# A change to a kernel

A Trainium2 kernel in Tile. Each change is traced through the code before it is run; then its result is given, and at the end why.

## The inputs

From the reference program:

~~~python
kernel_name = 'mk_macaron_d1_jaxref_r4_37a46c'
_drawn_inputs = setup_inputs
def setup_inputs(seed: int=0):
    np.random.seed(seed)
    _w = jnp.asarray
    def _L0_attn_setup():
        import jax, jax.numpy as jnp
        import numpy as np
        H = 16
        def _split_heads(t):
            B, N, D = t.shape
            return t.reshape(B, N, H, D // H).transpose(0, 2, 1, 3)
        key = jax.random.key(seed)
        ks = jax.random.split(key, 9)
        B, N, D = (4, 1024, 256)
        mk = lambda k, shape: jax.random.normal(k, shape, dtype=jnp.float32) * 0.02
        return {'x': jax.random.normal(ks[0], (B, N, D), dtype=jnp.float32), 'Wq': mk(ks[1], (D, D)), 'bq': mk(ks[2], (D,)), 'Wk': mk(ks[3], (D, D)), 'bk': mk(ks[4], (D,)), 'Wv': mk(ks[5], (D, D)), 'bv': mk(ks[6], (D,)), 'Wo': mk(ks[7], (D, D)), 'bo': mk(ks[8], (D,))}
    _L0_attn_in = _L0_attn_setup()
    def _L0_ffn_setup():
        import jax, jax.numpy as jnp
        import numpy as np
        E = 8
        K = 2
        CF = 1.25
        key = jax.random.key(seed)
        kx, kr, kg, ku, kd = jax.random.split(key, 5)
        D, F = (256, 1024)
        x = jax.random.normal(kx, (4, 512, D), dtype=jnp.float32)
        router_w = 0.02 * jax.random.normal(kr, (E, D), dtype=jnp.float32)
        wg = jax.random.normal(kg, (E, D, F), dtype=jnp.float32) / np.sqrt(D)
        wu = jax.random.normal(ku, (E, D, F), dtype=jnp.float32) / np.sqrt(D)
        wd = jax.random.normal(kd, (E, F, D), dtype=jnp.float32) / np.sqrt(F)
        return {'x': x, 'router_w': router_w, 'wg': wg, 'wu': wu, 'wd': wd}
    _L0_ffn_in = _L0_ffn_setup()
    _d = {'L0_attn_x': _L0_attn_in['x'], 'L0_attn_Wq': _L0_attn_in['Wq'], 'L0_attn_bq': _L0_attn_in['bq'], 'L0_attn_Wk': _L0_attn_in['Wk'], 'L0_attn_bk': _L0_attn_in['bk'], 'L0_attn_Wv': _L0_attn_in['Wv'], 'L0_attn_bv': _L0_attn_in['bv'], 'L0_attn_Wo': _L0_attn_in['Wo'], 'L0_attn_bo': _L0_attn_in['bo'], 'L0_ffn_router_w': _L0_ffn_in['router_w'], 'L0_ffn_wg': _L0_ffn_in['wg'], 'L0_ffn_wu': _L0_ffn_in['wu'], 'L0_ffn_wd': _L0_ffn_in['wd']}
    _x0 = _d['L0_attn_x']
    _d['L0_attn_x'] = jax.random.normal(jax.random.fold_in(jax.random.key(seed), 1), (4, 2048, 256), dtype=_x0.dtype)
    del _x0
    return _d
def setup_inputs(seed=0):
    import zlib
    import numpy as np
    out = dict(_drawn_inputs(seed))
    spreads = {}
    factors = {'L0_attn_Wq': 26.057,
     'L0_attn_bq': 200.0,
     'L0_attn_Wv': 8.0,
     'L0_attn_bv': 5.917,
     'L0_attn_Wo': 6.276}
    for name, (base, spread) in spreads.items():
        noise = np.random.default_rng([zlib.crc32(name.encode()), seed]).standard_normal(out[name].shape)
        drawn = base * np.exp(spread * noise) if base else spread * noise
        out[name] = jnp.asarray(drawn.astype(out[name].dtype))
    for name, factor in factors.items():
        out[name] = (out[name] * factor).astype(out[name].dtype)
    return out
~~~

## The kernel

This version passes the check below. Parts that the changes do not touch are left out, as marked.

~~~python
from contextlib import ExitStack
import concourse.bass as bass
import concourse.tile as tile
from concourse import mybir
from concourse.masks import make_identity
# ... lines 6 to 11 stand in the diff
AX = mybir.AxisListType
PSUM = bass.MemoryType.PSUM
DRAM = bass.MemoryType.DRAM
P = 128
H = 16
EPS = 1e-5
QSCALE = (16**0.5) ** (-0.25)
NOWHERE = 8191
# ... lines 20 to 35 left out
):
    nc = tc.nc
    B, N, D = x_in.shape
    E, _, F = wg.shape
    NJ = N // P
    T = B * NJ
    DC = D // P
    FC = F // P
    CAP = max(1, int(1.25 * B * N / E))
    ST = CAP // P
    CH = 4
    W = D + 2 * E
    const = ctx.enter_context(tc.tile_pool(name="const", bufs=1))
# ... lines 49 to 64 stand in the diff
    )
    heads = const.tile([P, P], F32, name="heads")
    nc.gpsimd.affine_select(
        out=heads, in_=ones, compare_op=ALU.is_ge, fill=0.0, base=0,
        pattern=[[-16, P // 16], [0, 16]], channel_multiplier=1,
    )
    nc.gpsimd.affine_select(
        out=heads, in_=heads, compare_op=ALU.is_ge, fill=0.0, base=15,
        pattern=[[16, P // 16], [0, 16]], channel_multiplier=-1,
# ... lines 74 to 103 stand in the diff
                ins.ins,
                other.ins.name,
                mybir.DependencyInfo(mybir.DependencyClass.Sync, mybir.DependencyReason.DATA),
                reason=why,
# ... lines 108 to 243 stand in the diff
    class RowList:
        def __init__(self, e, pool, ppool):
            self.e, self.pool, self.ppool = e, pool, ppool
            self.lo = {}
        def high(self):
            hi = self.pool.tile([P, T, HI], F16, tag="hi", name="hi", bufs=2)
            self.hv = self.pool.tile([P, T, 2, HI], F16, tag="hv", name="hv", bufs=2)
            shape = [P, T, HI]
            nc.vector.tensor_tensor(
# ... lines 253 to 262 stand in the diff
            shape = [P, TG, P]
            nc.vector.tensor_tensor(
                lo, spread(count.unsqueeze(1), shape),
                spread(slot_lo[:, self.e, g * TG : (g + 1) * TG].unsqueeze(2), shape), ALU.is_equal,
            )
            self.lo[g] = lo
        def products(self, g):
            lo = self.lo.pop(g)
            for t in range(g * TG, (g + 1) * TG):
                q = slice(t % Q * 32, t % Q * 32 + 32)
                nc.tensor.matmul(
                    self.ps[q, :], self.hv[:, t, :, :].rearrange("p k i -> p (k i)"), lo[:, t % TG, :],
                    start=(t < Q), stop=(t >= T - Q),
                )
        def end(self):
            sums = self.pool.tile([P, P], F32, tag="sums", name="sums", bufs=2)
            nc.scalar.copy(sums, self.ps)
            self.ps = self.ppool.tile([P, P], F32, tag="ix", name="ixT", bufs=1)
            nc.tensor.transpose(self.ps, sums, ident)
            ixf = self.pool.tile([P, HI], F32, tag="ixf", name="ixf", bufs=2)
            nc.vector.tensor_reduce(ixf, self.ps.rearrange("p (g i) -> p i g", i=HI), AX.X, ALU.add)
# ... lines 284 to 303 stand in the diff
            e, i0, n = chunks[k]
            got[k] = []
            for i in range(i0, i0 + n):
                r = pool.tile([P, W], F32, tag="r", name="r", bufs=14)
                nc.gpsimd.indirect_dma_start(
                    out=r, out_offset=None, in_=src[:, :],
                    in_offset=bass.IndirectOffsetOnAxis(ap=lists[e][:, i : i + 1], axis=0),
                )
                got[k].append(r)
# ... lines 313 to 316 left out
        def turn(k, c):
            if k >= len(chunks):
                return
            n = chunks[k][2]
            if c == 0:
                xTs[k] = pool.tile([P, DC, CH * P], F32, tag="xsT", name="xsT", bufs=2)
            ps = ppool.tile([P, CH * P], F32, tag="tr", name="tr", bufs=1)
# ... lines 324 to 331 stand in the diff
            first.low(g)
            first.products(g)
        lists[0] = first.end()
# ... lines 335 to 348 stand in the diff
                for f in range(FC):
                    fs = slice(f * P, (f + 1) * P)
                    pg = ppool.tile([P, CH * P], F32, tag="pg", name="pg", bufs=2)
# ... lines 352 to 365 left out
                    if f < CH:
                        blank(k + 1, f)
                    if f in (4, 6):
                        turn(k + 1, (f - 4) // 2)
                    if e + 1 < E:
# ... lines 371 to 389 stand in the diff
                    for f in range(FC):
                        nc.tensor.matmul(
                            po, hs[f][:, i * P : (i + 1) * P], wdt[:, f, :], start=(f == 0), stop=(f == FC - 1)
# ... lines 393 to 395 left out
                    ins = nc.gpsimd.indirect_dma_start(
                        out=dst[:, :],
                        out_offset=bass.IndirectOffsetOnAxis(ap=lists[e][:, i0 + i : i0 + i + 1], axis=0),
                        in_=eo, in_offset=None, compute_op=ALU.add,
                    )
                    tc.declare_no_dep(ins.ins, group=f"{name}{e}", reason="an expert's rows are distinct")
                    tc.add_to_no_dep_group(f"{name}{e}", ins.ins)
                    after(ins, sent[e - 1], "the rows' earlier sums")
# ... lines 404 to 410 stand in the diff
        wvx = const.tile([P, DC, D], F32, name="wvx")
        wox = const.tile([P, DC, W1], F32, name="wox")
        bqs = const.tile([P, D], F32, name="bqs")
        bvT = const.tile([P, DC], F32, name="bvT")
        boT = const.tile([P, DC], F32, name="boT")
        box = const.tile([P, W1], F32, name="box")
        mask = const.tile([P, P], F32, name="mask")
        nc.sync.dma_start(out=wqx[:, :, 0:D], in_=wq.rearrange("(c p) e -> p c e", p=P))
        nc.sync.dma_start(out=wvx, in_=wv.rearrange("(c p) e -> p c e", p=P))
        nc.sync.dma_start(out=wox[:, :, 0:D], in_=wo.rearrange("(c p) e -> p c e", p=P))
        nc.sync.dma_start(out=bqs, in_=bq.partition_broadcast(P))
# ... lines 422 to 436 stand in the diff
                    ps[:, c * D + k * P : c * D + (k + 1) * P], wox[:, k, c * P : (c + 1) * P], ident
# ... lines 438 to 444 stand in the diff
                    ps[:, k * E : (k + 1) * E], woT[:, c, k * P : (k + 1) * P], wqx[:, c, D:],
# ... lines 446 to 452 stand in the diff
            nc.tensor.matmul(ps[:, :E], bob, wqx[:, c, D:], start=(c == 0), stop=(c == DC - 1))
        nc.scalar.mul(box[:, D:], ps[:, :E], 1.0 / H)
# ... lines 455 to 467 stand in the diff
            nc.gpsimd.memset(r[:, :, D:], 1.0)
            ring.append(r)
        def stats(t, n):
            for i in range(t, t + n):
# ... lines 472 to 480 stand in the diff
                for c in range(DC):
                    nc.tensor.transpose(ps[:, k, c, :], xw[:, 2 * i + k, c * P : (c + 1) * P], ident)
            xT[i] = pool.tile([P, 2, DC, P], F32, tag="xT", name="xT", bufs=3)
            nc.scalar.copy(xT[i], ps)
        def project(i):
            qp[i] = ppool.tile([P, 2, 2 * D], F32, tag="qp", name="qp", bufs=1)
# ... lines 487 to 521 left out
            ps = ppool.tile([P, DC, 2, P], F32, tag="tr", name="trq", bufs=2)
# ... lines 523 to 529 left out
        def sums(i):
            b, first, last = i // PB, i % PB == 0, i % PB == PB - 1
# ... lines 532 to 540 left out
        parts = {}
# ... lines 542 to 550 left out
            ps = ppool.tile([P, DC, D], F32, tag="tr", name="trg", bufs=2)
# ... lines 552 to 557 left out
        def context_3(b):
            gT = parts[b]
            ps = ppool.tile([P, DC, D], F32, tag="tr", name="ctx", bufs=2)
# ... lines 561 to 567 left out
            for k in range(DC):
                nc.vector.scalar_tensor_tensor(
                    cxT[:, k, :], ps[:, k, 0:P], bvT[:, k : k + 1], mask, ALU.add, ALU.mult
                )
            parts[b] = cxT
        def context_4(b):
            cxT = parts.pop(b)
            ps = ppool.tile([P, 2, 2 * D], F32, tag="py", name="mops", bufs=1)
            for k in range(DC):
                nc.tensor.matmul(ps[:, k, 0:W1], cxT[:, k, :], wox[:, k, :], start=True, stop=True)
# ... lines 578 to 584 stand in the diff
                        ps[:, k, 0:W1], qT[i][:, c, k, :], mo[i // PB][:, c, :], start=(c == 0), stop=(c == DC - 1)
# ... lines 586 to 613 stand in the diff
                b3 = (i - 3) // PB - 1 if (i - 3) % PB == 0 else -1
# ... lines 615 to 621 stand in the diff
                if has(i):
                    turn_x(i)
                if has(i - 2):
                    share(i - 2)
                if has(i + 1):
# ... lines 627 to 632 left out
                if has(b3, B):
                    context_2(b3)
                if has(i - 1):
                    largest(i - 1)
                if has(i - 3):
                    turn_q(i - 3)
# ... lines 639 to 691 stand in the diff
]
_OUTS = [((4, 2048, 256), "float32")]
def kernel(**inputs):
# ... lines 695 to 701 left out
    for name in _INS:
        a = _np.ascontiguousarray(inputs[name])
        arrays[f"in_{name}_dram"] = a
        args.append(nc.dram_tensor(f"in_{name}_dram", a.shape, _mybir.dt.from_np(a.dtype), kind="ExternalInput").ap())
    for i, (shape, dtype) in enumerate(_OUTS):
        dt = _mybir.dt.from_np(_np.dtype(dtype))
        args.append(nc.dram_tensor(f"out_{i}_dram", shape, dt, kind="ExternalOutput").ap())
# ... lines 709 to 711 left out
    got = tuple(r.results[0][f"out_{i}_dram"] for i in range(len(_OUTS)))
    return got[0]
~~~

## The check

Each version is built for the chip and then run in the instruction-level simulator with its race detector on. The run must end, and the outputs must be finite and agree with the reference within bounds. A version can fail by a data race, a semaphore race, a deadlock, NaN or inf, wrong values, a read of memory that it has not written, or a refusal by the build. The simulator fills memory that was never written with NaN and refuses most reads of bytes that still belong to an earlier tile. Tile gives a tile its slot at its first write; tiles of one tag take their slots in the order in which the code first writes them, while other ready work may be reordered; a deadlock over slots is found when the kernel is built.

## Change 1, to the kernel above

~~~diff
--- before.py
+++ after.py
@@ -6,6 +6,7 @@
 from concourse._compat import with_exitstack
 F32 = mybir.dt.float32
 F16 = mybir.dt.float16
+I16 = mybir.dt.int16
 I32 = mybir.dt.int32
 AF = mybir.ActivationFunctionType
 ALU = mybir.AluOpType
@@ -49,16 +50,18 @@
     dram = ctx.enter_context(tc.tile_pool(name="dram", bufs=1, space=DRAM))
     rows = [dram.tile([B * N, W], F32, name=f"rows{k}") for k in range(2)]
     acc = dram.tile([B * N, D], F32, name="acc")
-    def of_batch(ap, b):
-        return ap[b * N : (b + 1) * N, :].rearrange("(p j) d -> p j d", p=P)
-    x_dram = [x_in[b].rearrange("(p j) d -> p j d", p=P) for b in range(B)]
-    out_dram = [out[b].rearrange("(p j) d -> p j d", p=P) for b in range(B)]
-    out_rows = out.rearrange("b n d -> (b n) d")
+    def tiles_of(ap):
+        return ap.rearrange("(t p) d -> p t d", p=P)
+    x_rows, out_rows = x_in.rearrange("b n d -> (b n) d"), out.rearrange("b n d -> (b n) d")
+    x_tiles, out_tiles, acc_tiles = tiles_of(x_rows), tiles_of(out_rows), tiles_of(acc)
     JL = NJ // 4
+    GT = T // (P // E)
     ident = const.tile([P, P], F32, name="ident")
     make_identity(nc, ident)
     ones = const.tile([P, P], F32, name="ones")
     nc.gpsimd.memset(ones, 1.0)
+    row_of_ones = const.tile([P, GT * P], F32, name="row_of_ones")
+    nc.gpsimd.memset(row_of_ones, 1.0)
     before = const.tile([P, P], F32, name="before")
     nc.gpsimd.affine_select(
         out=before, in_=ones, compare_op=ALU.is_gt, fill=0.0, base=0, pattern=[[1, P]], channel_multiplier=-1
@@ -74,30 +77,26 @@
     )
     rev = const.tile([P, E], F32, name="rev")
     nc.gpsimd.iota(rev, pattern=[[-1, E]], base=E, channel_multiplier=0, allow_small_or_imprecise_dtypes=True)
-    count = const.tile([P, P], F16, name="count")
-    nc.gpsimd.iota(count, pattern=[[1, P]], base=0, channel_multiplier=0, allow_small_or_imprecise_dtypes=True)
-    row_in = const.tile([P, B, NJ], F16, name="row_in")
-    nc.gpsimd.iota(
-        row_in, pattern=[[0, B], [1, NJ]], base=0, channel_multiplier=NJ, allow_small_or_imprecise_dtypes=True
-    )
-    row_of = const.tile([P, B, NJ], F16, name="row_of")
-    nc.gpsimd.iota(
-        row_of, pattern=[[N, B], [0, NJ]], base=0, channel_multiplier=0, allow_small_or_imprecise_dtypes=True
-    )
-    cont = const.tile([P, 2 * E * B, NJ], F32, name="cont")
-    nc.gpsimd.memset(cont, 1.0)
-    nc.gpsimd.memset(cont[:, :, 0:1], 0.0)
-    eps = const.tile([P, 1], F32, name="eps")
-    nc.gpsimd.memset(eps, EPS)
+    count = const.tile([P, P], I16, name="count")
+    nc.gpsimd.iota(count, pattern=[[1, P]], base=0, channel_multiplier=0)
+    row_in = const.tile([P, 1], F32, name="row_in")
+    nc.gpsimd.iota(row_in, pattern=[[0, 1]], base=0, channel_multiplier=1, allow_small_or_imprecise_dtypes=True)
+    row_of = const.tile([P, T], F16, name="row_of")
+    nc.gpsimd.iota(row_of, pattern=[[P, T]], base=0, channel_multiplier=0, allow_small_or_imprecise_dtypes=True)
+    group = const.tile([P, P], F16, name="group")
+    nc.gpsimd.tensor_copy(group, heads)
+    ahead = const.tile([P, P], F16, name="ahead")
+    nc.gpsimd.tensor_tensor(ahead, heads, before, ALU.mult)
+    minus_half = const.tile([P, 1], F32, name="minus_half")
+    nc.gpsimd.memset(minus_half, -0.5)
     wr = const.tile([E, D], F32, name="wr")
     nc.scalar.dma_start(out=wr, in_=router_w)
-    wrT = const.tile([P, DC, E], F32, name="wrT")
+    wrx = const.tile([P, DC, 32], F32, name="wrx")
     mv = const.tile([P, T, 2], F32, name="mv")
     rstd = const.tile([P, T], F32, name="rstd")
     shift = const.tile([P, T], F32, name="shift")
-    logits = const.tile([P, T, E], F32, name="logits")
-    slot_lo = const.tile([P, E, T], F16, name="slot_lo")
-    slot_hi = const.tile([P, E, T], F16, name="slot_hi")
+    slot_lo = const.tile([P, E, T], I16, name="slot_lo")
+    slot_hi = const.tile([P, E, T], I16, name="slot_hi")
     def after(ins, others, why):
         for other in others:
             tc.add_manual_dep(
@@ -108,136 +107,145 @@
             )
     def spread(ap, shape):
         return ap.to_broadcast(shape)
-    def norm_stats(x, b, pool):
-        for j in range(NJ):
-            st = pool.tile([P, 6], F32, tag="st", name="st", bufs=4)
-            nc.vector.bn_stats(st, x[:, j, :])
-            nc.vector.bn_aggr(mv[:, b * NJ + j, :], st)
+    def deviation(var, n, pool, dst):
+        ve = pool.tile([P, NJ], F32, tag="ve", name="ve", bufs=4)
+        nc.gpsimd.tensor_scalar(ve[:, :n], var, EPS, None, ALU.add)
+        nc.gpsimd.tensor_tensor(dst, ve[:, :n], spread(minus_half, [P, n]), ALU.pow)
+    def norm_of_batch(st, b, pool):
         ts = slice(b * NJ, (b + 1) * NJ)
-        sd = pool.tile([P, NJ], F32, tag="sd", name="sd", bufs=2)
-        nc.scalar.activation(sd, mv[:, ts, 1], AF.Sqrt, bias=eps)
-        nc.vector.reciprocal(rstd[:, ts], sd)
-    def normed(x, t, dst):
-        nc.vector.tensor_scalar(
-            dst, x[:, t % NJ, :], mv[:, t, 0:1], rstd[:, t : t + 1], ALU.subtract, ALU.mult
-        )
-    def transposed(src, pool, ppool, bufs=4):
-        ps = ppool.tile([P, DC, P], F32, tag="tr", name="tr")
-        for c in range(DC):
-            nc.tensor.transpose(ps[:, c, :], src[:, c * P : (c + 1) * P], ident)
-        dst = pool.tile([P, DC, P], F32, tag="xT", name="xT", bufs=bufs)
-        nc.scalar.copy(dst, ps)
-        return dst
-    def router_logits(x, xnw, b, pool, ppool):
-        norm_stats(x, b, pool)
-        for t in range(b * NJ, (b + 1) * NJ):
-            normed(x, t, xnw[:, t, 0:D])
-            xT = transposed(xnw[:, t, :], pool, ppool)
-            lg = ppool.tile([P, D], F32, tag="py", name="lg", bufs=2)
-            for c in range(DC):
-                nc.tensor.matmul(lg[:, :E], xT[:, c, :], wrT[:, c, :], start=(c == 0), stop=(c == DC - 1))
-            nc.vector.tensor_copy(logits[:, t, :], lg[:, :E])
-    def route(xnw, to, pool, ppool):
-        full = [P, T, E]
+        me, mo, ve, vo = (st[:, ts, k] for k in (1, 4, 2, 5))
         def new(name):
-            return pool.tile(full, F32, name=name)
-        def per_token(name):
-            return pool.tile([P, T], F32, name=name)
-        def per_expert(name, dtype=F32):
-            return pool.tile([P, E], dtype, name=name)
+            return pool.tile([P, NJ], F32, tag=name, name=name, bufs=2)
+        s, d, v = new("nsum"), new("ndif"), new("nvar")
+        nc.vector.tensor_tensor(d, me, mo, ALU.subtract)
+        nc.vector.tensor_tensor(v, ve, vo, ALU.add)
+        nc.vector.tensor_tensor(d, d, d, ALU.mult)
+        nc.vector.tensor_tensor(s, me, mo, ALU.add)
+        nc.vector.tensor_scalar(v, v, 1.0 / D, None, ALU.mult)
+        nc.vector.scalar_tensor_tensor(v, d, 0.25, v, ALU.mult, ALU.add)
+        deviation(v, NJ, pool, rstd[:, ts])
+        nc.vector.scalar_tensor_tensor(shift[:, ts], s, -0.5, rstd[:, ts], ALU.mult, ALU.mult)
+    def norm_row(xw, t, engine):
+        row, sc, sh = xw[:, t, 0:D], rstd[:, t : t + 1], shift[:, t : t + 1]
+        if engine is nc.scalar:
+            nc.scalar.activation(row, row, AF.Identity, bias=sh, scale=sc)
+        else:
+            engine.tensor_scalar(row, row, sc, sh, ALU.mult, ALU.add)
+    def choose(xw, w, b, pool):
+        ts = slice(b * NJ, (b + 1) * NJ)
+        full = [P, NJ, E]
+        def new(name):
+            return pool.tile(full, F32, tag=name, name=name, bufs=1)
+        def small(name):
+            return pool.tile([P, NJ], F32, tag=name, name=name, bufs=1)
         def tt(o, a, b, op):
             nc.vector.tensor_tensor(o, a, b, op)
         def tok(a):
             return spread(a.unsqueeze(2), full)
-        mx, sm, rs = per_token("mx"), per_token("sm"), per_token("rs")
-        prob, tmp = new("prob"), new("tmp")
-        nc.vector.tensor_reduce(mx, logits, AX.X, ALU.max)
-        tt(prob, logits, tok(mx), ALU.subtract)
-        nc.scalar.activation(prob, prob, AF.Exp)
-        nc.vector.tensor_reduce(sm, prob, AX.X, ALU.add)
+        revs = spread(rev.unsqueeze(1), full)
+        ex, tmp, p0, p1 = new("ex"), new("tmp"), new("p0"), new("p1")
+        mx, rs, b1, sm = small("mx"), small("rs"), small("b1"), small("sm")
+        tt(ex, xw[:, ts, D : D + E], tok(rstd[:, ts]), ALU.mult)
+        yield
+        nc.vector.tensor_reduce(mx, ex, AX.X, ALU.max)
+        tt(ex, ex, tok(mx), ALU.subtract)
+        nc.scalar.activation(ex, ex, AF.Exp)
+        yield
+        nc.vector.scalar_tensor_tensor(tmp, ex, 1.0, revs, ALU.is_equal, ALU.mult)
+        nc.vector.tensor_reduce(mx, tmp, AX.X, ALU.max)
+        yield
+        tt(p0, tmp, tok(mx), ALU.is_equal)
+        nc.vector.tensor_reduce(sm, ex, AX.X, ALU.add)
+        yield
         nc.vector.reciprocal(rs, sm)
-        tt(prob, prob, tok(rs), ALU.mult)
-        revs = spread(rev.unsqueeze(1), full)
-        pick, best = [new(f"pick{k}") for k in range(2)], [per_token(f"best{k}") for k in range(2)]
-        for k in range(2):
-            nc.vector.tensor_reduce(best[k], prob, AX.X, ALU.max)
-            tt(tmp, prob, tok(best[k]), ALU.is_equal)
-            tt(tmp, tmp, revs, ALU.mult)
-            nc.vector.tensor_reduce(mx, tmp, AX.X, ALU.max)
-            tt(pick[k], tmp, tok(mx), ALU.is_equal)
-            if k == 0:
-                nc.vector.scalar_tensor_tensor(prob, pick[0], -2.0, prob, ALU.mult, ALU.add)
-        tt(sm, best[0], best[1], ALU.add)
-        nc.vector.tensor_scalar(sm, sm, 1e-6, None, ALU.add)
-        nc.vector.reciprocal(rs, sm)
-        for k in range(2):
-            tt(best[k], best[k], rs, ALU.mult)
-        efull = [P, E, T]
-        def ex(a):
-            return spread(a.unsqueeze(2), efull)
-        w, etmp = pool.tile(efull, F32, name="w"), pool.tile(efull, F32, name="etmp")
-        tt(pick[0], pick[0], tok(best[0]), ALU.mult)
-        tt(pick[1], pick[1], tok(best[1]), ALU.mult)
-        tt(w, pick[0].rearrange("p t e -> p e t"), pick[1].rearrange("p t e -> p e t"), ALU.add)
-        by_token = w.rearrange("p e t -> p t e")
-        nc.vector.tensor_scalar(xnw[:, :, D : D + E], by_token, 0.5, None, ALU.mult)
-        nc.vector.tensor_scalar(xnw[:, :, D + E :], by_token, 0.0, None, ALU.is_gt)
-        for b in range(B):
-            nc.sync.dma_start(out=of_batch(to, b), in_=xnw[:, b * NJ : (b + 1) * NJ, :])
-        thr, cand, take = per_expert("thr", I32), per_expert("cand", I32), per_expert("take", I32)
-        part = per_expert("part")
+        nc.vector.scalar_tensor_tensor(ex, p0, -2.0, ex, ALU.mult, ALU.add)
+        yield
+        nc.vector.tensor_reduce(b1, ex, AX.X, ALU.max)
+        tt(tmp, ex, tok(b1), ALU.is_equal)
+        yield
+        tt(tmp, tmp, revs, ALU.mult)
+        nc.vector.tensor_reduce(mx, tmp, AX.X, ALU.max)
+        yield
+        tt(p1, tmp, tok(mx), ALU.is_equal)
+        tt(b1, b1, rs, ALU.mult)
+        yield
+        nc.vector.scalar_tensor_tensor(sm, rs, 1e-6, b1, ALU.add, ALU.add)
+        nc.vector.reciprocal(sm, sm)
+        tt(rs, rs, sm, ALU.mult)
+        tt(b1, b1, sm, ALU.mult)
+        yield
+        tt(p0, p0, tok(rs), ALU.mult)
+        tt(p1, p1, tok(b1), ALU.mult)
+        yield
+        tt(p0, p0, p1, ALU.add)
+        nc.vector.tensor_copy(w[:, :, ts].rearrange("p e t -> p t e"), p0)
+        yield
+        nc.vector.tensor_scalar(xw[:, ts, D : D + E], p0, 0.5, None, ALU.mult)
+        nc.vector.tensor_scalar(xw[:, ts, D + E :], p0, 0.0, None, ALU.is_gt)
+    def write_rows(xw, to, b):
+        ts = slice(b * NJ, (b + 1) * NJ)
+        nc.sync.dma_start(out=tiles_of(to)[:, ts, :], in_=xw[:, ts, :])
+    def route(w, pool, ppool):
+        FULL = [P, GT * P]
+        def new(name):
+            return pool.tile(FULL, F32, name=name)
+        def one(name, dtype=F32, n=1):
+            return pool.tile([P, n], dtype, name=name)
+        ps = ppool.tile([P, GT, P], F32, tag="turn", name="turn", bufs=1)
+        by_group = w.rearrange("p e (g r) -> p r (e g)", r=GT)
+        for r in range(GT):
+            nc.tensor.transpose(ps[:, r, :], by_group[:, r, :], ident)
+        wt = new("wt")
+        nc.vector.tensor_copy(wt, ps.rearrange("p r q -> p (r q)"))
+        thr, cand, take = one("thr", I32), one("cand", I32), one("take", I32)
+        part = one("part", F16)
+        above, tie = new("above"), new("tie")
         nc.vector.memset(thr, 0)
         nc.vector.memset(cand, 1 << 29)
         for bit in range(29, -1, -1):
-            tt(etmp, w, ex(cand.bitcast(F32)), ALU.is_ge)
-            nc.vector.tensor_reduce(part, etmp, AX.X, ALU.add)
-            ps = ppool.tile([P, 2 * E * B], F32, tag="cnt", name="reach", bufs=2)
-            nc.tensor.matmul(ps[:, :E], ones, part, start=True, stop=True)
-            nc.vector.tensor_scalar(take, ps[:, :E], float(CAP), float(1 << bit), ALU.is_ge, ALU.mult)
+            nc.vector.tensor_scalar(
+                above, wt, cand.bitcast(F32), 0.0, ALU.is_ge, ALU.add, accum_out=part
+            )
+            cnt = ppool.tile([P, 4], F32, tag="cnt", name="reach", bufs=1)
+            nc.tensor.matmul(cnt[:, :1], group, part, start=True, stop=True)
+            nc.vector.tensor_scalar(take, cnt[:, :1], float(CAP), float(1 << bit), ALU.is_ge, ALU.mult)
             if bit:
                 nc.vector.scalar_tensor_tensor(
                     cand, thr, 1 << (bit - 1), take, ALU.bitwise_or, ALU.bitwise_or
                 )
-            tt(thr, thr, take, ALU.bitwise_or)
-        thr_f = ex(thr.bitcast(F32))
-        masks = pool.tile([P, 2, E, T], F32, name="masks")
-        above, tie = masks[:, 0], masks[:, 1]
-        S = pool.tile([P, 2, E, T], F32, name="S")
-        tot = pool.tile([P, 2 * E, B], F32, name="tot")
-        cross = pool.tile([P, 2 * E, B], F32, name="cross")
-        need = per_expert("need")
-        tt(above, w, thr_f, ALU.is_gt)
-        tt(tie, w, thr_f, ALU.is_equal)
-        nc.vector.tensor_tensor_scan(
-            S.rearrange("p m e t -> p (m e t)"), cont.rearrange("p g j -> p (g j)"),
-            masks.rearrange("p m e t -> p (m e t)"), 0.0, ALU.mult, ALU.add,
+            nc.vector.tensor_tensor(thr, thr, take, ALU.bitwise_or)
+        thr_f = thr.bitcast(F32)
+        parts = one("parts", F16, 2)
+        nc.vector.tensor_scalar(above, wt, thr_f, 0.0, ALU.is_gt, ALU.add, accum_out=parts[:, 0:1])
+        nc.vector.tensor_scalar(tie, wt, thr_f, 0.0, ALU.is_equal, ALU.add, accum_out=parts[:, 1:2])
+        cnt = ppool.tile([P, 4], F32, tag="cnt", name="all", bufs=1)
+        nc.tensor.matmul(cnt[:, 0:1], group, parts[:, 0:1], start=True, stop=True)
+        nc.tensor.matmul(cnt[:, 1:3], ahead, parts, start=True, stop=True)
+        Sa, St = new("Sa"), new("St")
+        nc.vector.tensor_tensor_scan(St, row_of_ones, tie, 0.0, ALU.mult, ALU.add)
+        nums = one("nums", n=4)
+        need, off_a, off_t, need_t = (nums[:, k : k + 1] for k in range(4))
+        nc.vector.tensor_scalar(need, cnt[:, 0:1], -1.0, float(CAP), ALU.mult, ALU.add)
+        nc.vector.tensor_copy(nums[:, 1:3], cnt[:, 1:3])
+        nc.vector.tensor_tensor(need_t, need, off_t, ALU.subtract)
+        nc.vector.tensor_tensor_scan(Sa, row_of_ones, above, 0.0, ALU.mult, ALU.add)
+        nc.vector.scalar_tensor_tensor(tie, St, need_t, tie, ALU.is_le, ALU.mult)
+        nc.gpsimd.tensor_tensor(above, above, tie, ALU.add)
+        nc.vector.tensor_scalar(St, St, off_t, need, ALU.add, ALU.min)
+        nc.vector.scalar_tensor_tensor(Sa, Sa, off_a, St, ALU.add, ALU.add)
+        nc.vector.scalar_tensor_tensor(Sa, Sa, float(-1 - NOWHERE), above, ALU.add, ALU.mult)
+        ps = ppool.tile([P, GT, P], F32, tag="turn", name="back", bufs=1)
+        for r in range(GT):
+            nc.tensor.transpose(ps[:, r, :], Sa[:, r * P : (r + 1) * P], ident)
+        slot = pool.tile([P, E * T], I16, name="slot")
+        nc.vector.tensor_scalar(
+            slot.rearrange("p (q r) -> p q r", r=GT), ps.rearrange("p r q -> p q r"),
+            float(NOWHERE), None, ALU.add,
         )
-        by_run = S.rearrange("p m e (b j) -> p (m e b) j", b=B)
-        nc.vector.tensor_copy(tot, by_run[:, :, NJ - 1].rearrange("p (g b) -> p g b", b=B))
-        nc.vector.memset(cross, 0.0)
-        for b in range(1, B):
-            tt(cross[:, :, b], cross[:, :, b - 1], tot[:, :, b - 1], ALU.add)
-        nc.vector.tensor_reduce(part, tot[:, 0:E, :], AX.X, ALU.add)
-        ps = ppool.tile([P, 2 * E * B], F32, tag="cnt", name="all", bufs=2)
-        nc.tensor.matmul(ps[:, :E], ones, part, start=True, stop=True)
-        nc.vector.tensor_scalar(need, ps[:, :E], -1.0, float(CAP), ALU.mult, ALU.add)
-        ps = ppool.tile([P, 2 * E * B], F32, tag="cnt", name="ahead", bufs=2)
-        nc.tensor.matmul(ps, before, tot.rearrange("p g b -> p (g b)"), start=True, stop=False)
-        nc.tensor.matmul(ps, ones, cross.rearrange("p g b -> p (g b)"), start=False, stop=True)
-        tt(by_run, by_run, spread(ps.unsqueeze(2), [P, 2 * E * B, NJ]), ALU.add)
-        tt(etmp, S[:, 1], ex(need), ALU.is_le)
-        tt(tie, tie, etmp, ALU.mult)
-        tt(above, above, tie, ALU.add)
-        tt(S[:, 1], S[:, 1], ex(need), ALU.min)
-        tt(S[:, 0], S[:, 0], S[:, 1], ALU.add)
-        slot = pool.tile(efull, I32, name="slot")
-        half = pool.tile(efull, I32, name="half")
-        nc.vector.scalar_tensor_tensor(etmp, S[:, 0], float(-1 - NOWHERE), above, ALU.add, ALU.mult)
-        nc.vector.tensor_scalar(slot, etmp, float(NOWHERE), None, ALU.add)
-        nc.vector.tensor_scalar(half, slot, 7, None, ALU.logical_shift_right)
-        nc.vector.tensor_copy(slot_hi, half)
-        nc.vector.tensor_scalar(half, slot, P - 1, None, ALU.bitwise_and)
-        nc.vector.tensor_copy(slot_lo, half)
+        nc.vector.tensor_scalar(
+            slot_hi.rearrange("p e t -> p (e t)"), slot, 7, None, ALU.logical_shift_right
+        )
+        nc.vector.tensor_scalar(slot_lo.rearrange("p e t -> p (e t)"), slot, P - 1, None, ALU.bitwise_and)
     TG = 8
     Q = P // 32
     HI = 32 // 2
@@ -253,10 +261,8 @@
                 hi, spread(count[:, :HI].unsqueeze(1), shape),
                 spread(slot_hi[:, self.e, :].unsqueeze(2), shape), ALU.is_equal,
             )
-            for k, val in enumerate((row_in, row_of)):
-                nc.vector.tensor_tensor(
-                    self.hv[:, :, k, :], hi, spread(val.rearrange("p b j -> p (b j)").unsqueeze(2), shape), ALU.mult
-                )
+            nc.vector.tensor_scalar(self.hv[:, :, 0, :], hi, row_in, None, ALU.mult)
+            nc.vector.tensor_tensor(self.hv[:, :, 1, :], hi, spread(row_of.unsqueeze(2), shape), ALU.mult)
             self.ps = self.ppool.tile([P, P], F32, tag="ix", name="ix", bufs=1)
         def low(self, g):
             lo = self.pool.tile([P, TG, P], F16, tag="lo", name="lo", bufs=4)
@@ -284,20 +290,21 @@
             ix = self.pool.tile([P, HI], I32, tag="ixs", name="ixs", bufs=3)
             nc.vector.tensor_copy(ix, ixf)
             return ix
-    def experts(name, src, dst, wait_for, wpool, pool, ppool):
-        chunks = [(e, i0, min(CH, ST - i0)) for e in range(E) for i0 in range(0, ST, CH)]
-        weights, lists, got, xTs = {}, {}, {}, {}
+    def load_expert(e, wpool, weights):
+        if e >= E:
+            return
+        wgt = wpool.tile([P, DC, F], F32, tag="wgt", name="wgt")
+        wut = wpool.tile([P, DC, F], F32, tag="wut", name="wut")
+        wdt = wpool.tile([P, FC, D], F32, tag="wdt", name="wdt")
+        nc.sync.dma_start(out=wgt, in_=wg[e].rearrange("(c p) f -> p c f", p=P))
+        nc.sync.dma_start(out=wut, in_=wu[e].rearrange("(c p) f -> p c f", p=P))
+        nc.sync.dma_start(out=wdt, in_=wd[e].rearrange("(f p) d -> p f d", p=P))
+        weights[e] = wgt, wut, wdt
+    def experts(name, src, dst, wait_for, weights, wpool, pool, ppool):
+        SIZES = [ST % CH] * (ST % CH > 0) + [CH] * (ST // CH)
+        chunks = [(e, sum(SIZES[:k]), n) for e in range(E) for k, n in enumerate(SIZES)]
+        lists, got, xTs = {}, {}, {}
         sent = {-1: list(wait_for)}
-        def load(e):
-            if e >= E:
-                return
-            wgt = wpool.tile([P, DC, F], F32, tag="wgt", name="wgt")
-            wut = wpool.tile([P, DC, F], F32, tag="wut", name="wut")
-            wdt = wpool.tile([P, FC, D], F32, tag="wdt", name="wdt")
-            nc.sync.dma_start(out=wgt, in_=wg[e].rearrange("(c p) f -> p c f", p=P))
-            nc.sync.dma_start(out=wut, in_=wu[e].rearrange("(c p) f -> p c f", p=P))
-            nc.sync.dma_start(out=wdt, in_=wd[e].rearrange("(f p) d -> p f d", p=P))
-            weights[e] = wgt, wut, wdt
         def gather(k):
             if k >= len(chunks):
                 return
@@ -324,8 +331,6 @@
             for i in range(n):
                 nc.tensor.transpose(ps[:, i * P : (i + 1) * P], got[k][i][:, c * P : (c + 1) * P], ident)
             nc.vector.tensor_copy(xTs[k][:, c, : n * P], ps[:, : n * P])
-        load(0)
-        load(1)
         first = RowList(0, pool, ppool)
         first.high()
         for g in range(T // TG):
@@ -335,14 +340,14 @@
         gather(0)
         gather(1)
         with tc.manual_schedule(engines={mybir.EngineType.PE, mybir.EngineType.DVE, mybir.EngineType.Activation}):
-            for i in range(CH):
+            for i in range(chunks[0][2]):
                 blank(0, i)
             for c in range(DC):
                 turn(0, c)
             for k, (e, i0, n) in enumerate(chunks):
                 wgt, wut, wdt = weights[e]
                 xT = xTs.pop(k)
-                step = i0 // CH
+                step = k % len(SIZES)
                 if step == 0 and e + 1 < E:
                     following = RowList(e + 1, pool, ppool)
                 hs = []
@@ -371,19 +376,18 @@
                         if step == 0:
                             if f == 0:
                                 following.high()
+                            elif f % 2 == 0:
+                                following.low(f // 2 - 1)
+                            if f == FC - 1:
+                                following.products(0)
+                        elif step == 1:
+                            if f < 5:
+                                following.low(f + 3)
+                            if f + 1 < FC:
+                                following.products(f + 1)
                             else:
-                                following.low(f - 1)
-                            if f >= 3:
-                                following.products(f - 3)
-                        elif step == 1:
-                            if f == 0:
-                                following.low(FC - 1)
-                            if f in (1, 2, 3):
-                                following.products(f + FC - 4)
-                            if f == 5:
                                 lists[e + 1] = following.end()
-                    if f == 6:
-                        gather(k + 2)
+                gather(k + 2)
                 for i in range(n):
                     bank = ppool.tile([P, 2, D], F32, tag="po", name="po", bufs=2)
                     po = bank[:, 0, :]
@@ -404,7 +408,7 @@
                     sent.setdefault(e, []).append(ins)
                 del got[k]
                 if i0 + n == ST:
-                    load(e + 2)
+                    load_expert(e + 2, wpool, weights)
     W1 = D + E
     def attention_weights(pool, ppool):
         wqx = const.tile([P, DC, W1], F32, name="wqx")
@@ -422,15 +426,15 @@
         nc.sync.dma_start(out=bvT, in_=bv.rearrange("(c p) -> p c", p=P))
         nc.sync.dma_start(out=boT, in_=bo.rearrange("(c p) -> p c", p=P))
         nc.sync.dma_start(out=box[:, 0:D], in_=bo.partition_broadcast(P))
-        nc.gpsimd.tensor_copy(wqx[:, :, D:], wrT)
-        for w, n in ((wqx, W1), (wvx, D)):
-            ps = ppool.tile([P, 2 * D], F32, tag="prep", name="means", bufs=1)
+        nc.gpsimd.tensor_copy(wqx[:, :, D:], wrx[:, :, :E])
+        for w in (wqx[:, :, 0:D], wvx):
+            ps = ppool.tile([P, 2 * D], F32, tag="turn", name="means", bufs=1)
             for c in range(DC):
-                nc.tensor.matmul(ps[:, :n], ones, w[:, c, :], start=(c == 0), stop=(c == DC - 1))
-            mean = pool.tile([P, W1], F32, tag="mean", name="mean", bufs=2)
-            nc.scalar.mul(mean[:, :n], ps[:, :n], 1.0 / D)
-            nc.gpsimd.tensor_tensor(w, w, spread(mean[:, :n].unsqueeze(1), [P, DC, n]), ALU.subtract)
-        ps = ppool.tile([P, 2 * D], F32, tag="prep", name="woT", bufs=1)
+                nc.tensor.matmul(ps[:, :D], ones, w[:, c, :], start=(c == 0), stop=(c == DC - 1))
+            mean = pool.tile([P, D], F32, tag="mean", name="mean", bufs=2)
+            nc.scalar.mul(mean, ps[:, :D], 1.0 / D)
+            nc.gpsimd.tensor_tensor(w, w, spread(mean.unsqueeze(1), [P, DC, D]), ALU.subtract)
+        ps = ppool.tile([P, 2 * D], F32, tag="turn", name="woT", bufs=1)
         for c in range(DC):
             for k in range(DC):
                 nc.tensor.transpose(
@@ -438,7 +442,7 @@
                 )
         woT = pool.tile([P, DC, D], F32, name="woT")
         nc.scalar.copy(woT, ps.rearrange("p (c e) -> p c e", c=DC))
-        ps = ppool.tile([P, 2 * D], F32, tag="prep", name="wor", bufs=1)
+        ps = ppool.tile([P, 2 * D], F32, tag="turn", name="wor", bufs=1)
         for k in range(DC):
             for c in range(DC):
                 nc.tensor.matmul(
@@ -446,7 +450,7 @@
                     start=(c == 0), stop=(c == DC - 1),
                 )
         nc.scalar.copy(wox[:, :, D:], ps[:, : DC * E].rearrange("p (k e) -> p k e", k=DC))
-        ps = ppool.tile([P, 2 * D], F32, tag="prep", name="bor", bufs=1)
+        ps = ppool.tile([P, 2 * D], F32, tag="turn", name="bor", bufs=1)
         for c in range(DC):
             bob = pool.tile([P, P], F32, tag="bob", name="bob", bufs=2)
             nc.scalar.mul(bob, ones, boT[:, c : c + 1])
@@ -455,13 +459,12 @@
         nc.gpsimd.tensor_scalar(box[:, 0:D], box[:, 0:D], 1.0 / H, None, ALU.mult)
         nc.gpsimd.tensor_scalar(mask, heads, QSCALE * QSCALE, None, ALU.mult)
         return wqx, wvx, wox, bqs, bvT, box, mask
-    def attention(xw, weights, pool, ppool):
+    def attention(xw, w, to, weights, pool, ppool):
         wqx, wvx, wox, bqs, bvT, box, mask = weights
         PB = NJ // 2
         NP = T // 2
         xT, qp, qs, zs, eks, qT, mo, pcs = {}, {}, {}, {}, {}, {}, {}, {}
-        minus_half = pool.tile([P, 1], F32, name="minus_half")
-        nc.gpsimd.memset(minus_half, -0.5)
+        st3 = pool.tile([P, T, 6], F32, name="st3")
         ring = []
         for k in range(4):
             r = pool.tile([P, 2, D + 1], F32, name=f"xs{k}")
@@ -472,9 +475,7 @@
                 st = pool.tile([P, 6], F32, tag="st", name="st", bufs=4)
                 nc.vector.bn_stats(st, xw[:, i, 0:D])
                 nc.vector.bn_aggr(mv[:, i, :], st)
-            ve = pool.tile([P, 2], F32, tag="ve", name="ve", bufs=4)
-            nc.gpsimd.tensor_scalar(ve, mv[:, t : t + n, 1], EPS, None, ALU.add)
-            nc.gpsimd.tensor_tensor(rstd[:, t : t + n], ve, spread(minus_half, [P, n]), ALU.pow)
+            deviation(mv[:, t : t + n, 1], n, pool, rstd[:, t : t + n])
         def turn_x(i):
             ps = ppool.tile([P, 2, DC, P], F32, tag="tr", name="trx", bufs=2)
             for k in range(2):
@@ -578,7 +579,8 @@
             mo[b] = pool.tile([P, DC, W1], F32, tag="mo", name="mo", bufs=2)
             nc.vector.tensor_tensor(mo[b], ps[:, :, 0:W1], spread(box.unsqueeze(1), [P, DC, W1]), ALU.add)
         def add_y(i):
-            ps = ppool.tile([P, 2, 2 * D], F32, tag="py", name="py", bufs=1)
+            tag = "qp" if i >= NP - PB and i % 2 else "py"
+            ps = ppool.tile([P, 2, 2 * D], F32, tag=tag, name="py", bufs=1)
             for k in range(2):
                 for c in range(DC):
                     nc.tensor.matmul(
@@ -586,28 +588,39 @@
                     )
             del qT[i]
             return ps
+        choosing = []
         def take_y(i, ps):
             xs = xw[:, 2 * i : 2 * i + 2, 0:W1]
             nc.vector.tensor_tensor(xs, xs, ps[:, :, 0:W1], ALU.add)
-            stats(2 * i, 2)
-            b, j = 2 * i // NJ, 2 * i % NJ
-            if j % JL == 2:
-                at = j - 2
-                stored.append(
-                    nc.sync.dma_start(
-                        out=out_dram[b][:, at : at + JL, :], in_=xw[:, b * NJ + at : b * NJ + at + JL, 0:D]
-                    )
-                )
+            for t in (2 * i, 2 * i + 1):
+                nc.vector.bn_stats(st3[:, t, :], xw[:, t, 0:D])
+            t = 2 * i + 2 - JL
+            if t % JL == 0:
+                stored.append(nc.sync.dma_start(out=out_tiles[:, t : t + JL, :], in_=xw[:, t : t + JL, 0:D]))
             if i % PB == PB - 1:
-                ts = slice(b * NJ, (b + 1) * NJ)
-                nc.vector.tensor_tensor(
-                    logits[:, ts, :], xw[:, ts, D:W1], spread(rstd[:, ts].unsqueeze(2), [P, NJ, E]), ALU.mult
-                )
+                b = i // PB
+                norm_of_batch(st3, b, pool)
+                choosing.append((b, choose(xw, w, b, pool), [b * NJ + j for j in range(NJ)]))
+        def choose_on(n, m):
+            while choosing and n:
+                b, steps, tiles = choosing[0]
+                while n:
+                    n -= 1
+                    if next(steps, 0) == 0:
+                        steps = None
+                        break
+                for t in tiles[:m]:
+                    norm_row(xw, t, nc.scalar)
+                del tiles[:m]
+                if steps is None:
+                    for k, t in enumerate(tiles):
+                        norm_row(xw, t, nc.gpsimd if k % 2 else nc.scalar)
+                    write_rows(xw, to, b)
+                    choosing.pop(0)
         def has(i, n=NP):
             return 0 <= i < n
         LAST = NP + PB + 4
-        engines = {mybir.EngineType.PE, mybir.EngineType.DVE, mybir.EngineType.Activation, mybir.EngineType.Pool}
-        with tc.manual_schedule(engines=engines):
+        with tc.manual_schedule(engines=ENGINES):
             stats(0, 2)
             for i in range(LAST):
                 y = i - PB - 4
@@ -615,7 +628,7 @@
                 b4 = (i - 4) // PB - 1 if (i - 4) % PB == 0 else -1
                 if has(b3, B):
                     context_1(b3)
-                if has(b4, B):
+                if has(b4, B - 1):
                     context_4(b4)
                 if has(i - 2):
                     exp(i - 2)
@@ -639,53 +652,127 @@
                 ps = add_y(y) if has(y) else None
                 if has(b3, B):
                     context_3(b3)
+                if b3 == B - 1:
+                    context_4(b3)
                 if has(i - 3):
                     sums(i - 3)
+                if i < LAST - PB:
+                    choose_on(2, 2)
                 if has(y):
                     take_y(y, ps)
-    def norm_rows(xw, b):
-        for t in range(b * NJ, (b + 1) * NJ):
-            nc.scalar.activation(
-                xw[:, t, 0:D], xw[:, t, 0:D], AF.Identity, bias=shift[:, t : t + 1], scale=rstd[:, t : t + 1]
+            while choosing:
+                choose_on(1, 0)
+    def first_router(xw, w, to, pool, ppool):
+        NQ = T // 4
+        st = pool.tile([P, T, 6], F32, name="st")
+        xT, lT, choosing = {}, {}, []
+        def turn(q):
+            ps = ppool.tile([P, DC, 4 * P], F32, tag="tr", name="tr", bufs=2)
+            xT[q] = pool.tile([P, DC, 4 * P], F32, tag="xT", name="xT", bufs=2)
+            for c in range(DC):
+                for k in range(4):
+                    nc.tensor.transpose(
+                        ps[:, c, k * P : (k + 1) * P], xw[:, 4 * q + k, c * P : (c + 1) * P], ident
+                    )
+                nc.scalar.copy(xT[q][:, c, :], ps[:, c, :])
+        def logits(q):
+            ps = ppool.tile([P, P], F32, tag="lg", name="lg", bufs=1)
+            for c in range(DC):
+                for k in range(4):
+                    nc.tensor.matmul(
+                        ps[32 * k : 32 * k + 32, :], wrx[:, c, :], xT[q][:, c, k * P : (k + 1) * P],
+                        start=(c == 0), stop=(c == DC - 1),
+                    )
+            del xT[q]
+            lT[q] = pool.tile([P, P], F32, tag="lT", name="lT", bufs=2)
+            nc.scalar.copy(lT[q], ps)
+        def back(q):
+            ps = ppool.tile([P, P], F32, tag="lb", name="lb", bufs=1)
+            nc.tensor.transpose(ps, lT.pop(q), ident)
+            nc.vector.tensor_copy(
+                xw[:, 4 * q : 4 * q + 4, D : D + E], ps.rearrange("p (k m) -> p k m", k=4)[:, :, :E]
             )
+        def stats(q):
+            for t in range(4 * q, 4 * q + 4):
+                nc.vector.bn_stats(st[:, t, :], xw[:, t, 0:D])
+        def choose_on(n):
+            if not choosing:
+                return
+            b, steps, tiles = choosing[0]
+            for _ in range(n):
+                if next(steps, 0) == 0:
+                    steps = None
+                    break
+            for k, t in enumerate(tiles[:4] if steps else tiles):
+                norm_row(xw, t, nc.gpsimd if k % 2 else nc.scalar)
+            del tiles[:4]
+            if steps is None:
+                write_rows(xw, to, b)
+                choosing.pop(0)
+        for q in range(NQ + 2):
+            if q < NQ:
+                turn(q)
+                stats(q)
+            if 0 <= q - 1 < NQ:
+                logits(q - 1)
+            choose_on(4)
+            if q >= 2:
+                back(q - 2)
+                if (q - 2) % JL == JL - 1:
+                    b = (q - 2) // JL
+                    norm_of_batch(st, b, pool)
+                    choosing.append((b, choose(xw, w, b, pool), [b * NJ + j for j in range(NJ)]))
+        while choosing:
+            choose_on(4)
+    ENGINES = {mybir.EngineType.PE, mybir.EngineType.DVE, mybir.EngineType.Activation, mybir.EngineType.Pool}
     with tc.tile_pool(name="w1", bufs=2) as wpool:
+        weights = {}
         with tc.tile_pool(name="r1", bufs=1) as pool, tc.tile_pool(name="r1p", bufs=2, space=PSUM) as ppool:
-            xnw = pool.tile([P, T, W], F32, name="xnw")
-            for b in range(B):
-                x = pool.tile([P, NJ, D], F32, tag="x", name="x", bufs=2)
-                for s in range(0, NJ, JL):
-                    nc.sync.dma_start(out=x[:, s : s + JL, :], in_=x_dram[b][:, s : s + JL, :])
-                if b == 0:
-                    ps = ppool.tile([P, DC, P], F32, tag="tr", name="tr")
-                    for c in range(DC):
-                        nc.tensor.transpose(ps[:, c, :E], wr[:, c * P : (c + 1) * P], ident[:E, :E])
-                    nc.vector.tensor_copy(wrT, ps[:, :, :E])
-                router_logits(x, xnw, b, pool, ppool)
+            xw = pool.tile([P, T, W], F32, name="xw")
+            w = pool.tile([P, E, T], F32, name="w")
+            for t in range(0, T, JL):
+                nc.sync.dma_start(out=xw[:, t : t + JL, 0:D], in_=x_tiles[:, t : t + JL, :])
+            load_expert(0, wpool, weights)
+            with tc.manual_schedule(engines=ENGINES):
+                nc.gpsimd.memset(wrx, 0.0)
+                ps = ppool.tile([P, DC, P], F32, tag="turn", name="wrT", bufs=1)
+                for c in range(DC):
+                    nc.tensor.transpose(ps[:, c, :E], wr[:, c * P : (c + 1) * P], ident[:E, :E])
+                wrT = pool.tile([P, DC, E], F32, name="wrT")
+                nc.vector.tensor_copy(wrT, ps[:, :, :E])
+                ps = ppool.tile([P, DC, P], F32, tag="turn", name="means", bufs=1)
+                for c in range(DC):
+                    nc.tensor.matmul(ps[:, 0, :E], ones, wrT[:, c, :], start=(c == 0), stop=(c == DC - 1))
+                mean = pool.tile([P, E], F32, name="wr_mean")
+                nc.vector.tensor_scalar(mean, ps[:, 0, :E], 1.0 / D, None, ALU.mult)
+                nc.vector.tensor_tensor(
+                    wrx[:, :, :E], wrT, spread(mean.unsqueeze(1), [P, DC, E]), ALU.subtract
+                )
+                first_router(xw, w, rows[0], pool, ppool)
             att_weights = attention_weights(pool, ppool)
-            route(xnw, rows[0], pool, ppool)
+            route(w, pool, ppool)
         for b in range(B):
-            nc.scalar.dma_start(out=acc[b * N : (b + 1) * N, :], in_=x_in[b])
+            nc.sync.dma_start(out=acc[b * N : (b + 1) * N, :], in_=x_in[b])
+        load_expert(1, wpool, weights)
         with tc.tile_pool(name="f1", bufs=1) as pool, tc.tile_pool(name="f1p", bufs=2, space=PSUM) as ppool:
-            experts("first", rows[0], acc, [], wpool, pool, ppool)
+            experts("first", rows[0], acc, [], weights, wpool, pool, ppool)
     stored = []
     kept = tc.alloc_tile_pool(name="kept", bufs=1, side="right")
     xw = kept.tile([P, T, W], F32, name="xw")
+    w = kept.tile([P, E, T], F32, name="w")
     with tc.tile_pool(name="at", bufs=1) as pool, tc.tile_pool(name="atp", bufs=1, space=PSUM) as ppool:
-        for b in range(B):
-            for s in range(0, NJ, JL):
-                t = b * NJ + s
-                nc.sync.dma_start(out=xw[:, t : t + JL, 0:D], in_=of_batch(acc, b)[:, s : s + JL, :])
-        attention(xw, att_weights, pool, ppool)
+        for t in range(0, T, JL):
+            nc.sync.dma_start(out=xw[:, t : t + JL, 0:D], in_=acc_tiles[:, t : t + JL, :])
+        attention(xw, w, rows[1], att_weights, pool, ppool)
     with tc.tile_pool(name="w2", bufs=2) as wpool:
+        weights = {}
+        for e in range(2):
+            load_expert(e, wpool, weights)
         with tc.tile_pool(name="r2", bufs=1) as pool, tc.tile_pool(name="r2p", bufs=2, space=PSUM) as ppool:
-            nc.gpsimd.tensor_tensor(shift, mv[:, :, 0], rstd, ALU.mult)
-            nc.gpsimd.tensor_scalar(shift, shift, -1.0, None, ALU.mult)
-            for b in range(B):
-                norm_rows(xw, b)
-            route(xw, rows[1], pool, ppool)
+            route(w, pool, ppool)
         kept.release()
         with tc.tile_pool(name="f2", bufs=1) as pool, tc.tile_pool(name="f2p", bufs=2, space=PSUM) as ppool:
-            experts("second", rows[1], out_rows, stored, wpool, pool, ppool)
+            experts("second", rows[1], out_rows, stored, weights, wpool, pool, ppool)
 _INS = [
     "L0_attn_x", "L0_attn_Wq", "L0_attn_bq", "L0_attn_Wv", "L0_attn_bv", "L0_attn_Wo", "L0_attn_bo",
     "L0_ffn_router_w", "L0_ffn_wg", "L0_ffn_wu", "L0_ffn_wd",
~~~

### Trace

1. Hunks in diff order.
 - Header: `I16`.
 - Constants: token layout becomes `(t p) d -> p t d`; `row_of_ones`, `group`, `ahead`, `row_in`, `row_of`, `minus_half`, `wrx`; `count`, `slot_lo`, `slot_hi` become I16.
 - Norm and routing: `deviation`, `norm_of_batch`, `norm_row`, generator `choose`, `route` on transposed weights (PSUM tags `turn`, `cnt`).
 - `RowList.high`: row values from `row_in` and `row_of`.
 - `load_expert` hoisted; chunk sizes and the list schedule in `experts` change; `gather(k + 2)` moves.
 - `attention_weights`: `prep` becomes `turn`; only `wqx[:, :, 0:D]` is centred.
 - `attention`: `st3`, `add_y` may use tag `qp`, `take_y` and `choose_on` change, the last batch's `context_4` moves.
 - `first_router` and the main body are new.

2. Sizes: N=2048, NJ=16, T=64, DC=2, FC=8, JL=4, GT=64/16=4, CAP=1280, ST=10, PB=8, NP=32, LAST=44.

3. Are row numbers right in the new layout? Token = 128t+p. `row_of` is 128t up to 8064, a multiple of 128 and exact in F16. `row_in` is p, at most 127. Their products with a 0/1 `hi` are exact, and the fp32 sums give the row. Closed.

4. Does `route` keep token order? `by_group` has stride 64 for e and 4 for g with count 16, so (e g) is one step of 4. Partition (e,g) then holds r*128+q for tiles 4g..4g+3, which is token order. `heads` is block diagonal by 16, equal to P//E. `before[p,j]` is 1 for j>p, so `ahead` sums earlier groups of the same expert. `Sa + off_a + min(St + off_t, need)` is the 1-based slot, and `(S - 8192)*above + 8191` gives S-1 or 8191. The return write `p (q r)` lands at e*64+4g+r = e*T+t. The range fits int16. Closed.

5. Is the F16 `part` exact? A count is at most 512, below 2048. `group` and `part` are both F16 and the matmul writes fp32 PSUM. Whether the builder takes an F16 `accum_out` is not shown by the printed lines; the Trainium skill does not say. This stays a minor risk of refusal.

6. PSUM in `r1p`: `tr` is 2 banks x 2 = 4, `lg` 1, `lb` 1, `turn` 1, `cnt` 1. The total is 8 of 8 banks. `lg` takes four quadrant writes, each with its own `start`; the skill's PSUM page scopes the clear to bank x quadrant, so accumulation survives. In `cnt`, the second `start=True` clears bits but not the finished column's data. Closed.

7. Router algebra: x·(wr-mean)·rstd equals normed x·wr. `wrx` is cleared in full, then its first E columns are written before `logits`. `wqx[:, :, D:]` copies centred columns, so leaving them out of the later centring is right. The variance is (ve+vo)/256 + d²/4 and the shift is -s/2·rstd, consistent if fields 2 and 5 hold count times variance. In `choose` the maximum of `ex` is exp(0), compared with 1.0; this relies on an exact 1 there.

8. Expert schedule: SIZES=[2,4,4]. Step 0 makes `high`, low 0,1,2 at f=2,4,6, and products 0 at f=7. Step 1 makes low 3..7 at f=0..4, products 1..7 at f=0..6, and `end` at f=7. At most three `lo` tiles are alive of four. `gather(k + 2)` leaves up to 12 `r` tiles of 14. Closed. Weights 0 and 1 are loaded before each `experts` call and e+2 after its slot's last use.

9. `add_y` with tag `qp`: used only for y>=24 and odd, so y=25 at loop i=37. There are 32 pairs, so projections should have ended; the exact `project` call is left out. Shapes agree at [P,2,512].

10. Moved `context_4`: does it share a slot with a live tile? It allocates `tag="py", name="mops", bufs=1`. The new place follows `ps = add_y(y) if has(y) else None` and `context_3(b3)`, and precedes `take_y(y, ps)`.
 - `b3 = (i - 3) // PB - 1 if (i - 3) % PB == 0`. b3=3 needs i-3=32, so i=35.
 - There y = 35-8-4 = 23, and `has(23)` is true.
 - `tag = "qp" if i >= NP - PB and i % 2 else "py"`: inside `add_y` i is 23 and 23>=24 is false, so the tag is `py`.
 So at i=35 the single `py` slot holds y=23's product when `mops` is first written.

11. Who frees the slot? The only reader of y=23's `ps` is `nc.vector.tensor_tensor(xs, xs, ps[:, :, 0:W1], ALU.add)` in `take_y(23)`. `context_4(3)` has its own Vector instruction earlier: `nc.vector.tensor_tensor(mo[b], ps[:, :, 0:W1], ...)`, reading `mops`.
 - TensorE's `mops` matmul needs the slot, so it waits for `take_y(23)`.
 - Vector's `mo` add needs that matmul.
 - `take_y(23)` stands behind the `mo` add on Vector.
 This is a cycle of three.

12. Can reordering break it? The loop runs under `tc.manual_schedule(engines=ENGINES)`, and ENGINES includes both PE and DVE, so by its name those engines keep code order. Tiles of one tag are also first written in code order, so `mops` cannot overtake y=23's tile. A freely scheduled DVE could take `take_y(23)` first, since it does not need `mo[3]`; naming DVE in the manual schedule points against that.

13. Check against earlier trips and the old code. For batches 0..2, `context_4(b4)` still runs at the top of a trip; any preceding `take_y` has already emptied `py`, and `add_y` comes later. Batch 3 in the old order ran at i=36, also at the top, before `add_y(24)`. Only the moved call sits between `add_y` and `take_y`. The `qp` alternation would help from y=25, two trips too late.

14. Remaining places: `choose_on` touches only SBUF and frees no `py` tile. `stored` DMAs read `xw` before `norm_row` overwrites it, in traced order. `kept` is released after `route(w, ...)`. Nothing else fails.

15. Ranking: the cycle at i=35 over the single `py` slot follows from printed lines and loop numbers, provided the manual schedule holds code order; the build should find it. The F16 accumulator output would be met earlier, but only as a possible refusal. The forecast is a deadlock over the PSUM slot, in the attention loop.

Verdict before the run: it deadlocks (chance of passing: 10 in 100).

### Result

The version deadlocked.

~~~text
DeadlockException: Deadlock detected!
Tile mops_7722 (needed by I-7723, InstMatmult from kernel.py::578) is waiting for a slot of tag 'py' of pool 'atp' (bufs=1); all of that tag's slots are held by py_7709.
If the tiles on a line above must be live at the same time, raise bufs= for their tag or give some of them another tag.
  line 796, in kernel: with _tile.TileContext(nc) as tc:
~~~

## Trying a fix

Steps 10 to 13 found this: `mops_7722` is the moved `context_4(3)`'s tile and `py_7709` is pair 23's product, held until `take_y(23)`. Pair 23 needs the other tag; the bound `NP - PB` starts the alternation at 25, so lowering it by one keeps the move.

~~~diff
--- before.py
+++ after.py
@@ -580,5 +580,5 @@
             nc.vector.tensor_tensor(mo[b], ps[:, :, 0:W1], spread(box.unsqueeze(1), [P, DC, W1]), ALU.add)
         def add_y(i):
-            tag = "qp" if i >= NP - PB and i % 2 else "py"
+            tag = "qp" if i >= NP - PB - 1 and i % 2 else "py"
             ps = ppool.tile([P, 2, 2 * D], F32, tag=tag, name="py", bufs=1)
             for k in range(2):
~~~

Pair 23 now takes `qp`, so `mops` waits only for `take_y(22)`, a trip earlier; pair 24 then waits for the `mo` add. No bank is added, and the shapes agree. By i=35 the last projection, of pair 31, is likely read, though some of its readers are left out. The chief risk is a later fault that the deadlock hid, such as the second `route` or wrong values. Chance of passing: 85 in 100.

The patched version passed the check.

The run confirms that moving pair 23 to `qp` removes the deadlock, and that no later fault shows in the check; the patched version was not run on a chip. The patch cures the fault and keeps the moved `context_4`. "needs the other tag" is too strong: another tag for `mops` in `context_4` would also part the two tiles. That the last projection is read by i=35 was likely, resting on left-out lines.

## Why change 1 failed

A one-slot tag cannot serve a second tile between the first tile's producer and its last reader when, on the engine that holds that reader, code order puts work that needs the second tile first. The rule comes from Tile's slots and the held order of `manual_schedule`. Before the change, `context_4` ran at the top of a trip, after the previous `take_y` and ahead of the next `add_y`.

On a chip. The build stops while the instructions are being ordered, so no program exists and nothing reaches a chip.

The trace in hindsight. Steps 10 to 12 decided it. The deadlock settles the doubt in step 12: the scheduler did not move `take_y(23)` ahead.

Step 14's "Nothing else fails" was not traced in full, but it holds for the check, since the patched version differs from the failing one only in the bound of the tag test in `add_y`. Step 8's "up to 12 `r` tiles" is too high: any three successive chunks, of sizes 2, 4 and 4, hold 10, so its conclusion against 14 is unchanged. Step 14's "touches only SBUF" is too narrow, since `choose_on` also calls `write_rows`, which writes DRAM; it touches no PSUM, so "frees no `py` tile" holds. Step 1's "only `wqx[:, :, 0:D]` is centred" holds of `wqx` alone, since the same loop still centres `wvx`.

Step 9 rested on the left-out call of `project`, as it says, and step 12 partly on the name of `manual_schedule`. The doubt of step 5 over the F16 `accum_out` is settled for the check, since the patched version keeps those lines. The recounted numbers 35, 23 and 24 stand.

To carry over. When a call that allocates from a one-slot tag is moved between a tile's producer and its last reader under a manual schedule, work out which tag each holds on that exact trip, including any conditional tag.
